# A change to a kernel

A Trainium2 kernel in Tile for eight cores. Each change is traced through the code before it is run; then its result is given, and at the end why.

## The inputs

From the reference program:

~~~python
kernel_name = 'mk_decoder_postln_d1_seqx_r4_d88e9d'
~~~

The reference program's inputs, by name, type and shape, before any split over the cores:

~~~text
x: bfloat16 [4, 512, 256]
ctx_1024: bfloat16 [4, 64, 256]
L0_attn_wq: bfloat16 [256, 256]
L0_attn_wk: bfloat16 [256, 256]
L0_attn_wv: bfloat16 [256, 256]
L0_attn_wo: bfloat16 [256, 256]
L0_xattn_wq: bfloat16 [256, 256]
L0_xattn_bq: bfloat16 [256]
L0_xattn_wk: bfloat16 [256, 256]
L0_xattn_bk: bfloat16 [256]
L0_xattn_wv: bfloat16 [256, 256]
L0_xattn_bv: bfloat16 [256]
L0_xattn_wo: bfloat16 [256, 256]
L0_xattn_bo: bfloat16 [256]
L0_ffn_router_w: bfloat16 [256, 8]
L0_ffn_router_b: bfloat16 [8]
L0_ffn_w1: bfloat16 [8, 256, 256]
L0_ffn_b1: bfloat16 [8, 256]
L0_ffn_w2: bfloat16 [8, 256, 256]
L0_ffn_b2: bfloat16 [8, 256]
~~~

## The kernel

This version passes the check below. Parts that the changes do not touch are left out, as marked.

~~~python
import ml_dtypes
import numpy as np
import concourse.bass as bass
import concourse.tile as tile
from concourse import mybir
F32 = mybir.dt.float32
BF16 = mybir.dt.bfloat16
ALU = mybir.AluOpType
AF = mybir.ActivationFunctionType
AX = mybir.AxisListType
PSUM = bass.MemoryType.PSUM
NEG = -30000.0
PICKED = -1.0e30
def input_shard_spec():
    return {
        "x": (("core_a", "core_b"), None, None),
        "ctx_1024": (("core_a", "core_b"), None, None),
        "L0_attn_wq": ("hbm", None),
        "L0_attn_wk": ("hbm", None),
        "L0_attn_wv": ("hbm", None),
    }
C_ID, C_CT, C_M1, C_M2, C_TRI, C_IOTA, C_RA, C_MB, C_MC, C_SB, C_SC, C_TROW = (
    0, 128, 256, 384, 512, 640, 768, 774, 779, 797, 809, 817)
C_I64 = 817 + 512
C_NI64 = C_I64 + 128
C_N = C_NI64 + 128
def _constants():
    k = np.arange(128)[:, None]
    q = np.arange(128)[None, :]
    cb = np.zeros((128, C_N), np.float32)
    cb[:, C_ID:C_ID + 128] = k == q
    cb[:, C_CT:C_CT + 128] = np.where(k > q, NEG, 0.0)
    lt = (k < q).astype(np.float32)
    cb[:, C_M1:C_M1 + 128] = np.where(k == q, -1024.0, 1.0 - lt)
    cb[:, C_M2:C_M2 + 128] = np.where(k == q, -2048.0, 2 * lt)
    cb[:, C_TRI:C_TRI + 128] = lt
    cb[:, C_IOTA:C_IOTA + 128] = q + 1
    cb[:, C_RA:C_RA + 6] = [1, -1, 0, 2, 1, 0]
    for j in range(4):
        r = 32 * j + 16
        cb[r, C_MB] = 4
        cb[r + 1, C_MB] = 512
        cb[r + 2, C_MB + 1 + j] = 4
        for g in range(2):
            cb[r, C_MC + 9 * g] = 4
            cb[r + 1, C_MC + 9 * g] = 512
            cb[r + 2, C_MC + 9 * g + 1 + 4 * g + j] = 4
    cb[:12, C_SB:C_SB + 12] = lt[:12, :12]
    cb[:8, C_SC:C_SC + 8] = lt[:8, :8]
    cb[:, C_TROW:C_TROW + 512] = np.repeat(np.arange(4), 128)
    cb[:, C_NI64:C_NI64 + 128] = np.where(k == q, -64.0, 0.0)
    cb[:, C_I64:C_I64 + 128] = np.where(k == q, 64.0, 0.0)
    cf = np.zeros((128, 512 + 128 + 16), np.float32)
    cf[:, :512] = np.arange(512)
    cf[:, 512:640] = np.eye(128)
    cf[:, 640:656] = np.repeat(np.arange(4) * 128, 4)
    qp = np.zeros((128, 4, 8, 32), np.float32)
    qp[:, :, :, 16] = np.arange(128)[:, None, None]
    qp[:, :, :, 17] = np.arange(4)[None, :, None]
    qp[:, :, :, 18] = 1
    return cb.astype(ml_dtypes.bfloat16), cf, qp.astype(ml_dtypes.bfloat16).reshape(128, 1024)
def kernel(tc, ins, outs):
    nc = tc.nc
# ... lines 64 to 67 left out
    with (
        tc.tile_pool(name="const", bufs=1) as cpool,
        tc.tile_pool(name="wts", bufs=1) as wpool,
        tc.tile_pool(name="acts", bufs=1) as apool,
        tc.tile_pool(name="work", bufs=2) as work,
        tc.tile_pool(name="ab", bufs=2, space=PSUM) as psab,
        tc.tile_pool(name="ps", bufs=2, space=PSUM) as ps,
        tc.tile_pool(name="pst", bufs=1, space=PSUM) as pst,
        tc.tile_pool(name="pso", bufs=1, space=PSUM) as pso,
    ):
        cbn, cfn, qpn = _constants()
        cb = cpool.tile([128, C_N], BF16, name="cb")
        cf = cpool.tile([128, 656], F32, name="cf")
        q_pad = apool.tile([128, 4, 8, 32], BF16, name="q_pad")
        ident = cb[:, C_ID:C_ID + 128]
        identf = cf[:, 512:640]
        ones = cpool.tile([128, 512], BF16, name="ones")
        nc.vector.memset(ones[:], 1.0)
        nhalf = cpool.tile([128, 2], F32, name="nhalf")
        nc.vector.memset(nhalf[:], -0.5)
        gm = cpool.tile([128, 8], F32, name="gm")
        nc.gpsimd.memset(gm[:], 1.0)
        nc.gpsimd.affine_select(gm[:], gm[:], pattern=[[-16, 8]], compare_op=ALU.is_ge, fill=0.0, base=0, channel_multiplier=1)
        nc.gpsimd.affine_select(gm[:], gm[:], pattern=[[16, 8]], compare_op=ALU.is_ge, fill=0.0, base=15, channel_multiplier=-1)
        oh8 = cpool.tile([8, 8, 128], BF16, name="oh8")
        nc.gpsimd.memset(oh8[:], 0.0)
        nc.gpsimd.affine_select(oh8[:], oh8[:], pattern=[[-1, 8], [0, 128]], compare_op=ALU.not_equal, fill=1.0, base=0, channel_multiplier=1)
        oh16 = cpool.tile([16, 16, 64], BF16, name="oh16")
        nc.gpsimd.memset(oh16[:], 0.0)
        nc.gpsimd.affine_select(oh16[:], oh16[:], pattern=[[-1, 16], [0, 64]], compare_op=ALU.not_equal, fill=1.0, base=0, channel_multiplier=1)
        isz = cpool.tile([128, 1], F32, name="isz")
        x_bf = apool.tile([128, 4, 256], BF16, name="x_bf")
# ... lines 100 to 102 left out
        w3 = wpool.tile([128, 3, 256], BF16, name="w3")
        for i, n in enumerate(("wq", "wk", "wv")):
            (nc.scalar, nc.sync, nc.scalar)[i].dma_start(w3[:, i, :], ins["L0_attn_" + n][:, :])
        nc.gpsimd.dma_start(q_pad[:].rearrange("p t h d -> p (t h d)"), nc.inline_tensor(qpn, name="const_qp")[:, :])
        nc.scalar.dma_start(cb[:, 128:], cbd[:, 128:])
        nc.gpsimd.dma_start(cf[:], nc.inline_tensor(cfn, name="const_f")[:, :])
        x_own = apool.tile([128, 2, 256], BF16, name="x_own")
        nc.sync.dma_start(x_own[:], ins["x"][0, bass.ds(half * 256, 256), :].rearrange("(t p) c -> p t c", p=128))
        wo = wpool.tile([128, 2, 256], BF16, name="wo")
        nc.sync.dma_start(wo[:], ins["L0_attn_wo"][:].rearrange("(t p) c -> p t c", p=128))
        xw = {}
        for n in ("wq", "wk", "wv", "wo"):
            xw[n] = wpool.tile([128, 2, 256], BF16, name="x" + n)
            nc.sync.dma_start(xw[n][:], ins["L0_xattn_" + n].rearrange("(t p) c -> p t c", p=128))
        ctx_bf = apool.tile([64, 256], BF16, name="ctx_bf")
        nc.sync.dma_start(ctx_bf[:], ins["ctx_1024"][0])
        bq = wpool.tile([128, 2], BF16, name="bq")
        bk = wpool.tile([128, 2], BF16, name="bk")
        nc.gpsimd.dma_start(bq[:], ins["L0_xattn_bq"][:].rearrange("(t p) -> p t", p=128))
        nc.gpsimd.dma_start(bk[:], ins["L0_xattn_bk"][:].rearrange("(t p) -> p t", p=128))
        bv = wpool.tile([1, 256], BF16, name="bv")
        bo = wpool.tile([1, 256], BF16, name="bo")
        nc.gpsimd.dma_start(bv[:], ins["L0_xattn_bv"][:].unsqueeze(0))
        nc.gpsimd.dma_start(bo[:], ins["L0_xattn_bo"][:].unsqueeze(0))
        rw = wpool.tile([128, 2, 8], BF16, name="rw")
        nc.gpsimd.dma_start(rw[:], ins["L0_ffn_router_w"][:].rearrange("(t p) e -> p t e", p=128))
        rb = wpool.tile([1, 8], BF16, name="rb")
        nc.gpsimd.dma_start(rb[:], ins["L0_ffn_router_b"][:].unsqueeze(0))
        b1 = wpool.tile([128, 8, 2], BF16, name="b1")
        nc.gpsimd.dma_start(b1[:], ins["L0_ffn_b1"][:].rearrange("e (t p) -> p e t", p=128))
        b2 = wpool.tile([8, 256], BF16, name="b2")
        nc.gpsimd.dma_start(b2[:], ins["L0_ffn_b2"][:, :])
        w1 = wpool.tile([128, 8, 2, 256], BF16, name="w1")
        w2 = wpool.tile([128, 8, 2, 256], BF16, name="w2")
        def transpose_to(dst, srcs, p=128):
            pt = pst.tile([128, len(srcs), 128], BF16, name="pt", tag="pt")
            for i, s in enumerate(srcs):
                nc.tensor.transpose(pt[:, i, :p], s, ident[:p, :p])
            nc.any.tensor_copy(dst, pt[:, :, :p])
        xT = apool.tile([128, 2, 512], BF16, name="xT")
        w3T = wpool.tile([128, 2, 3, 128], BF16, name="w3T")
        with tc.high_priority():
            ptx = psab.tile([128, 2, 4, 128], BF16, name="ptx", tag="ab")
            ptw = psab.tile([128, 2, 3, 128], BF16, name="ptw", tag="ab")
# ... lines 147 to 156 left out
        k_pad = apool.tile([128, 4, 8, 32], BF16, name="k_pad")
        v_aug = apool.tile([128, 4, 8, 17], BF16, name="v_aug")
        qTm = apool.tile([128, 8, 512], BF16, name="qTm", tag="bigB")
        kT = apool.tile([128, 2, 512], BF16, name="kT")
# ... lines 161 to 164 left out
        sA_all = apool.tile([128, 8, 1024], BF16, name="sA_all")
        sE_all = apool.tile([128, 8, 512], BF16, name="sE_all")
# ... lines 167 to 172 left out
        sC = [apool.tile([128, 2, 256], BF16, name=f"sC{i}") for i in range(4)]
        misc = pso.tile([128, 512], F32, name="misc")
        def keep_warm(n, after):
            for _ in range(n):
                nc.tensor.matmul(misc[:], ident, after, start=True, stop=True)
        y_all = apool.tile([128, 4, 24, 16], BF16, name="y_all")
        a_all = apool.tile([128, 4, 24, 16], F32, name="a_all", tag="bigD")
        with tc.high_priority():
            pqs = []
            for u in range(2):
                pq = psab.tile([128, 2, 512], F32, name="pq", tag="ab")
# ... lines 184 to 192 left out
        top_all = apool.tile([128, 4, 24, 8], F32, name="top_all")
        def top2(ts, lo, n):
            for t in ts:
                for f in range(lo, lo + n):
                    nc.vector.max(top_all[:, t, f, :], a_all[:, t, f, :])
        def wT(src, name):
            dst = wpool.tile([128, 2, 256], BF16, name=name)
            pt = pst.tile([128, 2, 2, 128], BF16, name="pt", tag="pt")
            for c in range(2):
                for t in range(2):
                    nc.tensor.transpose(pt[:, c, t, :], src[:, t, c * 128:(c + 1) * 128], ident)
            nc.any.tensor_copy(dst[:].rearrange("p c (t k) -> p c t k", t=2), pt[:])
            return dst
        xwT = {n: wT(xw[n], "xT" + n) for n in ("wq", "wk", "wv", "wo")}
        ctxT = apool.tile([128, 2, 64], BF16, name="ctxT")
        transpose_to(ctxT[:], [ctx_bf[:, c * 128:(c + 1) * 128] for c in range(2)], p=64)
        bqf = wpool.tile([128, 2], F32, name="bqf")
        bkf = wpool.tile([128, 2], F32, name="bkf")
        nc.vector.tensor_copy(bqf[:], bq[:])
        nc.vector.tensor_scalar(bkf[:], bk[:], 0.25, None, ALU.mult)
        kbd = apool.tile([128, 2, 8, 64], BF16, name="kbd")
        for d in range(2):
            pk = ps.tile([128, 512], F32, name="pk", tag="ps")
            for c in range(2):
                nc.tensor.matmul(pk[:, :64], xwT["wk"][:, c, d * 128:(d + 1) * 128], ctxT[:, c, :], start=(c == 0), stop=(c == 1))
            k2 = work.tile([128, 64], F32, name="k2")
            nc.scalar.activation(k2[:], pk[:, :64], AF.Identity, bias=bkf[:, d:d + 1], scale=0.25)
            nc.gpsimd.tensor_tensor(kbd[:, d], k2[:].unsqueeze(1).to_broadcast([128, 8, 64]), gm[:].unsqueeze(2).to_broadcast([128, 8, 64]), ALU.mult)
        vbd = apool.tile([128, 8, 2, 17], BF16, name="vbd")
# ... lines 222 to 224 left out
        pv = ps.tile([128, 512], F32, name="pv", tag="ps")
# ... lines 226 to 234 left out
        rwf = wpool.tile([128, 2, 8], F32, name="rwf")
        rbf = wpool.tile([1, 8], F32, name="rbf")
        b1f = wpool.tile([128, 8, 2], F32, name="b1f")
# ... lines 238 to 240 left out
        rank_row = nc.inline_tensor(np.array([[1.0] * 8] + [[0.0] * 8] * 7, dtype="float32"), name="is_rank0")
        flag = apool.tile([8, 1], F32, name="flag")
        nc.sync.dma_start(flag[:], rank_row[bass.ds(pid, 1), :].rearrange("a p -> p a"))
        qs = apool.tile([128, 4, 8], F32, name="qs")
        with tc.high_priority():
            for u in range(2):
                t0 = 2 * u
                top2((t0, t0 + 1), 0, 16)
                keep = work.tile([128, 2, 16, 16], BF16, name="keep")
# ... lines 250 to 252 left out
        def transposed_qk(g):
            ptk = (psab if g == 0 else pst).tile([128, 4, 128], BF16, name="ptk", tag="ab" if g == 0 else "pt")
# ... lines 255 to 258 left out
            ptq = (ps if g == 0 else pst).tile([128, 4, 128], BF16, name="ptq", tag="ps" if g == 0 else "pt")
# ... lines 260 to 272 left out
        late = work.tile([128, 1], F32, name="late")
# ... lines 274 to 277 left out
        keepv = work.tile([128, 4, 8, 16], BF16, name="keepv")
        nc.vector.tensor_tensor(keepv[:], a_all[:, :, 16:24], top_all[:, :, 16:24, 1:2].to_broadcast([128, 4, 8, 16]), ALU.is_ge)
        nc.vector.tensor_tensor(v_aug[:, :, :, 0:16], y_all[:, :, 16:24], keepv[:], ALU.mult)
        km = apool.tile([128, 8], F32, name="km")
        nc.vector.tensor_tensor(qs[:], top_all[:, :, 0:8, 0], top_all[:, :, 0:8, 1], ALU.add)
        nc.vector.tensor_reduce(km[:], top_all[:, :, 8:16, 0].rearrange("p t h -> p h t"), AX.X, ALU.max)
        pk8 = ps.tile([128, 512], F32, name="pk8", tag="ps")
        nc.tensor.transpose(pk8[:8, :128], km[:], identf)
        kmx = apool.tile([8, 1], F32, name="kmx")
        nc.vector.tensor_reduce(kmx[:], pk8[:8, :128], AX.X, ALU.max)
        kdiag = apool.tile([8, 8], F32, name="kdiag")
        nc.vector.tensor_scalar(kdiag[:], identf[:8, :8], kmx[:], None, ALU.mult)
        onef = cpool.tile([128, 128], F32, name="onef")
        nc.vector.memset(onef[:], 1.0)
        pkb = ps.tile([128, 512], F32, name="pkb", tag="ps")
        nc.tensor.matmul(pkb[:, :8], onef[0:8, :], kdiag[:], start=True, stop=True)
        bound = apool.tile([128, 4, 8], F32, name="bound")
        nc.vector.tensor_tensor(bound[:], qs[:], pkb[:, :8].unsqueeze(1).to_broadcast([128, 4, 8]), ALU.mult)
        ones128 = ones[:, 0:128]
        eps = cpool.tile([128, 2], F32, name="eps")
        nc.gpsimd.memset(eps[:, 0:1], -1e-30)
        nc.gpsimd.memset(eps[:, 1:2], 1e-30)
        mone = cpool.tile([128, 4], F32, name="mone")
        nc.gpsimd.memset(mone[:], -1.0)
        m64 = cpool.tile([128, 1], F32, name="m64")
        nc.gpsimd.memset(m64[:], -64.0)
        i64 = cb[:, C_I64:C_I64 + 128]
        ni64 = cb[:, C_NI64:C_NI64 + 128]
        causal_t = cb[:, C_CT:C_CT + 128]
        o_own = apool.tile([128, 4, 128], BF16, name="o_own")
        cnt = [misc[:, 32 * g:32 * g + 32].rearrange("p (t h x) -> p t h x", t=4, h=4) for g in range(2)]
        pos = [misc[:, 64 + 68 * i:132 + 68 * i].rearrange("p (t d) -> p t d", t=4) for i in range(4)]
        hard = apool.tile([128, 2, 4, 4], BF16, name="hard")
        state = {}
        def scores(pr, masked):
            pc = ps.tile([128, 2, 256], F32, name="pc", tag="ps")
            for i in range(2):
                h = 2 * pr + i
                g = h // 4
                pa = psab.tile([128, 1024], F32, name="pa", tag="ab")
                for c, dst in ((0, pa[:, 0:512]), (1, pa[:, 512:896]), (3, pa[:, 896:1024]), (2, pc[:, i, :])):
                    nc.tensor.matmul(dst, kT[:, g, c * 128:(c + 1) * 128], qTm[:, h, c * 128:512], start=(c < 2 or (c == 2 and i == 0)), stop=False, skip_group_check=True)
                    nc.tensor.matmul(dst[:, 0:128], ident, causal_t, start=False, stop=True, skip_group_check=True)
                if masked:
                    nc.tensor.matmul(pa[:, 512:1024], i64, sA[h][:, 512:1024], start=False, stop=True, skip_group_check=True)
                    nc.tensor.matmul(pa[:, 0:512], ni64, sR[h][:], start=False, stop=True, skip_group_check=True)
                yield i, h, pa
            if masked:
                nc.tensor.matmul(pc[:].rearrange("p a b -> p (a b)"), i64, sC[pr][:].rearrange("p a b -> p (a b)"), start=False, stop=True, skip_group_check=True)
            yield 2, None, pc
        sR = {}
        def rank(pr):
            for i in range(2):
                h = 2 * pr + i
                rk = ps.tile([128, 512], F32, name="rk", tag="ps")
                nc.tensor.matmul(rk[:], cb[:, C_M1:C_M1 + 128], sA[h][:, 0:512], start=True, stop=False)
                nc.tensor.matmul(rk[:], cb[:, C_M2:C_M2 + 128], sE[h], start=False, stop=False)
                nc.tensor.matmul(rk[:, 128:512], ones128, sA[h][:, 512:896], start=False, stop=False)
                nc.tensor.matmul(rk[:, 384:512], ones128, sA[h][:, 896:1024], start=False, stop=False)
                nc.tensor.matmul(rk[:, 256:512], ones128, sC[pr][:, i, :], start=False, stop=False)
                nc.tensor.matmul(rk[:], ones128, cb[:, C_TROW:C_TROW + 512], start=False, stop=True)
                sR[h] = work.tile([128, 512], BF16, name="sR", bufs=4)
                nc.scalar.activation(sR[h][:], rk[:], AF.Sign)
        def signs(pr):
            for i, h, p in scores(pr, False):
                if i < 2:
                    nc.scalar.activation(sA[h][:, 64:1024], p[:, 64:1024], AF.Sign, bias=eps[:, 0:1])
                    nc.vector.tensor_scalar(sE[h][:, 64:512], p[:, 64:512], 0.0, 0.5, ALU.is_ge, ALU.subtract)
                else:
                    nc.scalar.activation(sC[pr][:], p[:], AF.Sign, bias=eps[:, 0:1])
        def exps(pr):
            eC = work.tile([128, 2, 256], BF16, name="eC")
            eA = []
            for i, h, p in scores(pr, True):
                if i < 2:
                    e = work.tile([128, 1024], BF16, name="eA", bufs=4)
                    nc.scalar.activation(e[:], p[:], AF.Exp, bias=m64[:])
                    eA.append(e)
                else:
                    nc.scalar.activation(eC[:], p[:], AF.Exp, bias=m64[:])
            state[pr] = (eA, eC)
        def chunk(a, c_, i, c, t):
            if c == 0:
                return a[:, 128 * t:128 * t + 128]
            if c == 1:
                return a[:, 512 + 128 * (t - 1):512 + 128 * t]
            if c == 3:
                return a[:, 896:1024]
            return c_[:, i, 128 * (t - 2):128 * (t - 1)]
        def count(pr):
            for i in range(2):
                h = 2 * pr + i
                g, j = h // 4, h % 4
                for t in range(4):
                    dst = cnt[g][:, t, j, :]
                    nc.tensor.matmul(dst, sA[h][:, 128 * t:128 * t + 128], cb[:, C_RA:C_RA + 2], start=True, stop=False)
                    nc.tensor.matmul(dst, sE[h][:, 128 * t:128 * t + 128], cb[:, C_RA + 2:C_RA + 4], start=False, stop=(t == 0))
                    for c in range(1, t + 1):
                        nc.tensor.matmul(dst, chunk(sA[h], sC[pr], i, c, t), cb[:, C_RA + 4:C_RA + 6], start=False, stop=(c == t))
        def finish(pr):
            eA, eC = state.pop(pr)
            for i in range(2):
# ... lines 380 to 382 left out
                for t in range(4):
                    for c in range(t + 1):
                        nc.tensor.matmul(po[:, t, :], chunk(pA, eC, i, c, t), v_aug[:, c, h, :], start=(c == 0), stop=(c == t))
                pos_ = work.tile([128, 4, 17], F32, name="pos_")
                nc.scalar.activation(pos_[:], po, AF.Copy)
                rd = work.tile([128, 4], F32, name="rd")
                nc.gpsimd.tensor_tensor(rd[:], pos_[:, :, 16], mone[:], ALU.pow)
                nc.gpsimd.tensor_tensor(o_own[:, :, 16 * h:16 * h + 16], pos_[:, :, 0:16], rd[:].unsqueeze(2).to_broadcast([128, 4, 16]), ALU.mult)
        def flags(g):
            ct = work.tile([128, 4, 4], F32, name="ct")
            fl = work.tile([128, 4, 4], F32, name="fl")
            f2 = work.tile([128, 4, 4], F32, name="f2")
            bd = cf[:, 640:656].rearrange("p (t h) -> p t h", t=4)
            nc.vector.tensor_tensor(ct[:], cnt[g][:, :, :, 0], bd, ALU.add)
            nc.vector.tensor_tensor(fl[:], cnt[g][:, :, :, 1], ct[:], ALU.add)
            nc.vector.tensor_scalar(fl[:], fl[:], 0.0, None, ALU.is_lt)
            nc.vector.scalar_tensor_tensor(fl[:], ct[:], 0.0, fl[:], ALU.is_gt, ALU.max)
            nc.vector.tensor_scalar(f2[:], bound[:, :, 4 * g:4 * g + 4], 312.0, None, ALU.is_gt)
            nc.vector.tensor_tensor(hard[:, g], fl[:], f2[:], ALU.max)
        def search(name, H, n, heads, kcols, tri_c, groups, pst, tg, pst2, tg2):
            nk = kcols // 128
            pp = pst.tile([128, 512], F32, name="pp", tag=tg)
            nc.tensor.matmul(pp[:n, 0:1], H, ones[:, 0:1], start=True, stop=True)
            tot = work.tile([n, 128], BF16, name="tot" + name)
            nc.vector.tensor_copy(tot[:], pp[:n, 0:1].to_broadcast([n, 128]))
            pp2 = pst.tile([128, 512], F32, name="pp2", tag=tg)
            nc.tensor.matmul(pp2[:, :n], cb[:, C_TRI:C_TRI + 128], H, start=True, stop=False)
            nc.tensor.matmul(pp2[:, :n], tot[:], cb[:n, tri_c:tri_c + n], start=False, stop=True)
            slot = work.tile([128, n], BF16, name="slot" + name)
            nc.vector.scalar_tensor_tensor(slot[:], pp2[:, :n], 1.0, H, ALU.add, ALU.mult)
            G = work.tile([128, n, 128], BF16, name="G" + name, bufs=1)
            nc.vector.tensor_tensor(G[:], cb[:, C_IOTA:C_IOTA + 128].unsqueeze(1).to_broadcast([128, n, 128]), slot[:].unsqueeze(2).to_broadcast([128, n, 128]), ALU.is_equal)
            yield
            ng = len(groups)
            ph = pst.tile([128, 2, 128], F32, name="phq", tag=tg)
            for gi, g in enumerate(groups):
                for j in range(4):
                    cols = [(i, t) for i, (t, h) in enumerate(heads) if h == 4 * g + j]
                    for a, (i, t) in enumerate(cols):
                        nc.tensor.matmul(ph[32 * j:32 * j + 32, gi, :], q_pad[:, t, 4 * g + j, :], G[:, i, :], start=(a == 0), stop=(a == len(cols) - 1))
            qh = work.tile([128, 2, 128], BF16, name="qh" + name)
            nc.scalar.activation(qh[:, :ng], ph[:, :ng], AF.Copy, scale=0.25)
            nh = 4 * ng
            mc = C_MB if ng == 1 else C_MC
            pm_ = pst.tile([128, 512], F32, name="pmeta", tag=tg)
            for gi in range(ng):
                nc.tensor.matmul(pm_[:, :1 + nh], qh[:, gi, :], cb[:, mc + 9 * gi:mc + 9 * gi + 1 + nh], start=(gi == 0), stop=(gi == ng - 1))
            meta = work.tile([128, 9], F32, name="meta" + name)
            nc.vector.tensor_copy(meta[:, :1 + nh], pm_[:, :1 + nh])
            qb = work.tile([128, 1], F32, name="qb" + name)
            nc.vector.tensor_scalar(qb[:], meta[:, 0:1], 1e25, 5e24, ALU.mult, ALU.add)
            ramp = work.tile([128, kcols], F32, name="ramp" + name, bufs=1)
            nc.scalar.activation(ramp[:, :kcols], cf[:, :kcols], AF.Identity, bias=qb[:], scale=-1e25)
            psh = pst.tile([128, 512], F32, name="psh", tag=tg)
            for gi, g in enumerate(groups):
                nc.tensor.matmul(psh[:, :kcols], qh[:, gi, :], kT[:, g, :kcols], start=(gi == 0), stop=(gi == ng - 1))
            s = work.tile([128, kcols], F32, name="s" + name, bufs=1)
            nc.vector.tensor_tensor(s[:, :kcols], psh[:, :kcols], ramp[:, :kcols], ALU.min)
            yield
            buf = work.tile([128, kcols], F32, name="buf" + name, bufs=1)
            top = work.tile([128, 8, 8], F32, name="top" + name)
            for r in range(8):
                src = s if r == 0 else buf
                nc.vector.max(top[:, r, :], src[:, :kcols])
                nc.vector.match_replace(buf[:, :kcols], top[:, r, :], src[:, :kcols], PICKED)
                if r == 0:
                    nm = work.tile([128, 1], F32, name="nm" + name)
                    nc.vector.tensor_scalar(nm[:], top[:, 0, 0:1], -1.0, None, ALU.mult)
                    p = work.tile([128, kcols], BF16, name="p" + name, bufs=1)
                    nc.scalar.activation(p[:, :kcols], s[:, :kcols], AF.Exp, bias=nm[:])
                if r % 2 == 1:
                    yield
            den = work.tile([128, 1], F32, name="den" + name)
            pm = work.tile([128, kcols], BF16, name="pm" + name, bufs=1)
            nc.vector.scalar_tensor_tensor(pm[:, :kcols], buf[:, :kcols], PICKED * 0.5, p[:, :kcols], ALU.is_lt, ALU.mult, accum_out=den[:])
            pt = pst2.tile([128, 4, 128], BF16, name="pt", tag=tg2)
            for c in range(nk):
                nc.tensor.transpose(pt[:, c, :], pm[:, c * 128:(c + 1) * 128], ident)
            pmT = work.tile([128, 4, 128], BF16, name="pmT" + name, bufs=1)
            nc.scalar.activation(pmT[:, :nk], pt[:, :nk], AF.Copy)
            hs = work.tile([128, 8], F32, name="hs" + name)
            nc.vector.reciprocal(den[:], den[:])
            nc.vector.tensor_scalar(hs[:, :nh], meta[:, 1:1 + nh], den[:], None, ALU.mult)
            pv = pst2.tile([128, 8, 16], F32, name="pvh", tag=tg2)
            h0 = 4 * groups[0]
            for c in range(nk):
                nc.tensor.matmul(pv[:, :nh, :], pmT[:, c, :], v_aug[:, c, h0:h0 + nh, 0:16], start=(c == 0), stop=(c == nk - 1))
            oh_ = work.tile([128, 8, 16], BF16, name="oh" + name)
            nc.vector.tensor_tensor(oh_[:, :nh, :], pv[:, :nh, :], hs[:, :nh].unsqueeze(2).to_broadcast([128, nh, 16]), ALU.mult)
            sc = work.tile([128, kcols], BF16, name="sc" + name, bufs=1)
            nc.gpsimd.tensor_scalar(sc[:, :kcols], cf[:, :kcols], meta[:, 0:1], None, ALU.is_equal)
            pad = pst2.tile([128, 4, 8, 16], F32, name="pad", tag=tg2)
            for t in sorted({t for t, _ in heads}):
                nc.tensor.matmul(pad[:, t, :nh, :], sc[:, 128 * t:128 * t + 128], oh_[:, :nh, :], start=True, stop=True)
            hm_ = hard[:].bitcast(mybir.dt.uint16)
            for g in groups:
                for t in sorted({t for t, _ in heads}):
                    gi = 4 * (g - groups[0])
                    nc.vector.copy_predicated(
                        o_own[:, t, 64 * g:64 * g + 64].rearrange("p (h d) -> p h d", h=4),
                        hm_[:, g, t, :].unsqueeze(2).to_broadcast([128, 4, 16]),
                        pad[:, t, gi:gi + 4, :])
            yield
        def step(*its):
            for it in its:
                next(it, None)
        hB = [[(t, 4 * g + j) for t in (1, 2, 3) for j in range(4)] for g in range(2)]
        hC = [(0, h) for h in range(8)]
        nc.vector.tensor_copy(w1[:, 0, 0, 0:1], kT[:, 0, 0:1])
        nc.vector.tensor_copy(w2[:, 0, 0, 0:1], kT[:, 0, 0:1])
        nc.sync.dma_start(w1[:], ins["L0_ffn_w1"][:].rearrange("e (t p) h -> p e t h", p=128))
        nc.sync.dma_start(w2[:], ins["L0_ffn_w2"][:].rearrange("e (t p) h -> p e t h", p=128))
        signs(0)
        transposed_qk(1)
        signs(1)
        count(0)
        count(1)
        flags(0)
        sB0 = search("B0", hard[:, 0, 1:4, :].rearrange("p t h -> p (t h)"), 12, hB[0], 512, C_SB, (0,), pst, "pt", pst, "pt")
        step(sB0)
        signs(2)
        step(sB0)
        signs(3)
        count(2)
        count(3)
        flags(1)
        sB1 = search("B1", hard[:, 1, 1:4, :].rearrange("p t h -> p (t h)"), 12, hB[1], 512, C_SB, (1,), pst, "pt", ps, "ps")
        hardC = apool.tile([128, 8], BF16, name="hardC")
        nc.vector.tensor_copy(hardC[:].rearrange("p (g h) -> p g h", g=2), hard[:, :, 0, :])
        sC_ = search("Cx", hardC[:], 8, hC, 128, C_SC, (0, 1), pst, "pt", pst, "pt")
        step(sB1)
        step(sB1)
# ... lines 515 to 517 left out
        for pr in range(4):
# ... lines 519 to 521 left out
            finish(pr)
        for it in (sB0, sC_, sB1):
            for _ in range(8):
                step(it)
        oT_own = apool.tile([128, 512], BF16, name="oT_own")
        transpose_to(oT_own[:].rearrange("p (t k) -> p t k", t=4), [o_own[:, t, :] for t in range(4)])
        oT_all = apool.tile([128, 8, 512], BF16, name="oT_all", tag="bigB")
        with tc.collective(replica_groups=[list(range(8))], shared_outs=[oT_all[:]], sems=1) as cc:
            inc = cc.remote_dma_broadcast_einops(oT_all[:], oT_own[:], remote_sem=cc.sems[0], repeat="R p f -> S p R f")
            cc.wait_inc(cc.sems[0], inc, acquire=[oT_all[:]])
        oT = apool.tile([128, 2, 256], BF16, name="oT")
# ... lines 533 to 536 left out
        def layernorm(y, dst, dst2=None):
            st = work.tile([128, 6], F32, name="st")
            mv = work.tile([128, 2], F32, name="mv")
            nc.vector.bn_stats(st[:], y)
            nc.vector.bn_aggr(mv[:], st[:])
            rs = work.tile([128, 1], F32, name="rs")
            nc.vector.tensor_scalar(rs[:], mv[:, 1:2], 1e-5, None, ALU.add)
            nc.gpsimd.tensor_tensor(rs[:], rs[:], nhalf[:, 0:1], ALU.pow)
            nc.vector.tensor_scalar(dst, y, mv[:, 0:1], rs[:], ALU.subtract, ALU.mult)
            if dst2 is not None:
                nc.vector.tensor_scalar(dst2, y, mv[:, 0:1], rs[:], ALU.subtract, ALU.mult)
        x1 = apool.tile([128, 2, 256], F32, name="x1")
        x1b = apool.tile([128, 2, 256], BF16, name="x1b")
        keep_warm(9, oT_own[:])
        for t in range(2):
            pa = ps.tile([128, 512], F32, name="pa1", tag="ps")
            for c in range(2):
                nc.tensor.matmul(pa[:, :256], oT[:, c, t * 128:(t + 1) * 128], woT[:, c, :], start=(c == 0), stop=(c == 1))
            y1 = work.tile([128, 256], F32, name="y1")
# ... lines 556 to 558 left out
        x1T = apool.tile([128, 2, 256], BF16, name="x1T")
        pt1 = pst.tile([128, 2, 2, 128], BF16, name="pt1", tag="pt")
# ... lines 561 to 565 left out
        q2T = apool.tile([128, 2, 256], BF16, name="q2T")
        for d in range(2):
            pq2 = ps.tile([128, 512], F32, name="pq2", tag="ps")
# ... lines 569 to 574 left out
        m2T = apool.tile([16, 256], BF16, name="m2T")
        ptm = pst.tile([128, 2, 128], BF16, name="ptm", tag="pt")
        for t in range(2):
            psr = psab.tile([128, 2, 512], F32, name="psr", tag="ab")
            for d in range(2):
                nc.tensor.matmul(psr[:, d, :], q2T[:, d, t * 128:(t + 1) * 128], kbd[:, d].rearrange("p a b -> p (a b)"), start=True, stop=True)
            mx = work.tile([128, 16], F32, name="mx")
            for d in range(2):
                nc.vector.tensor_reduce(mx[:, 8 * d:8 * d + 8], psr[:, d, :].rearrange("p (a b) -> p a b", a=8), AX.X, ALU.max)
            mb = work.tile([128, 16], BF16, name="mb")
# ... lines 585 to 588 left out
        p2 = apool.tile([128, 8, 256], BF16, name="p2", tag="bigC")
        for pr2 in range(4):
            psc = (psab if pr2 % 2 == 0 else ps).tile([128, 2, 256], F32, name="psc", tag=("ab", "ps")[pr2 % 2])
# ... lines 592 to 597 left out
        o2 = apool.tile([128, 2, 256], BF16, name="o2")
        po2s = [pool_.tile([128, 16, 17], F32, name="po2", tag=tag_) for pool_, tag_ in ((psab, "ab"), (ps, "ps"))]
# ... lines 600 to 602 left out
        o2T = apool.tile([128, 2, 256], BF16, name="o2T")
        pt2 = pst.tile([128, 2, 2, 128], BF16, name="pt2", tag="pt")
        keep_warm(3, p2[:, 6:8].rearrange("p a b -> p (a b)"))
        for t in range(2):
            rd2 = work.tile([128, 16], F32, name="rd2")
# ... lines 608 to 613 left out
        x2 = apool.tile([128, 2, 256], F32, name="x2")
        for t in range(2):
            pa = ps.tile([128, 512], F32, name="pa2", tag="ps")
# ... lines 617 to 619 left out
            y1 = work.tile([128, 256], F32, name="y1")
# ... lines 621 to 623 left out
        x2Tf = apool.tile([128, 2, 256], F32, name="x2Tf")
        x2T = apool.tile([128, 2, 256], BF16, name="x2T")
        ptf = psab.tile([128, 2, 256], F32, name="ptf", tag="ab")
# ... lines 627 to 633 left out
        pl = ps.tile([128, 2, 8], F32, name="pl", tag="ps")
        t8 = apool.tile([128, 2, 8], F32, name="t8")
# ... lines 636 to 641 left out
        df = apool.tile([128, 2], F32, name="df")
        nc.vector.tensor_tensor(df[:], t8[:, :, 1], t8[:, :, 0], ALU.subtract)
        e2 = apool.tile([128, 2], F32, name="e2")
        nc.scalar.activation(e2[:], df[:], AF.Exp)
        gl = apool.tile([128, 2], F32, name="gl")
        nc.scalar.activation(gl[:], e2[:], AF.Gelu)
        g12 = apool.tile([128, 2, 2], F32, name="g12")
        oh = apool.tile([128, 2, 2, 8], F32, name="oh")
# ... lines 650 to 655 left out
        wm = apool.tile([128, 2, 8], F32, name="wm")
        nc.vector.tensor_tensor(wm[:], oh[:, 0], oh[:, 1], ALU.add)
        wmb = apool.tile([128, 2, 8], BF16, name="wmb")
        nc.vector.tensor_scalar(wmb[:], wm[:], 320.0, None, ALU.min)
        sums_p = ps.tile([8, 2], F32, name="sums_p", tag="ps")
# ... lines 661 to 663 left out
        sums = apool.tile([8, 2], F32, name="sums")
        nc.vector.tensor_copy(sums[:], sums_p[:])
        wmT = [apool.tile([8, 256], BF16, name=f"wmT{i}") for i in range(2)]
        def mask_rows(i):
            ptw_ = pst.tile([128, 2, 128], BF16, name="ptw_", tag="pt")
            for t in range(2):
                nc.tensor.transpose(ptw_[:8, t, :], wmb[:, t, :], ident)
            nc.vector.tensor_copy(wmT[i][:].rearrange("p (t k) -> p t k", t=2), ptw_[:8])
        mask_rows(0)
        all_sums = apool.tile([8, 8, 2], F32, name="all_sums")
# ... lines 674 to 676 left out
        pf = [ps.tile([128, 512], F32, name=f"pf{t}", tag="ps") for t in range(2)]
        hms, wbs = {}, {}
        def mask_bc(e):
            pb = pst.tile([128, 2, 256], F32, name="pb", tag="pt")
            for i in range(2):
                nc.tensor.matmul(pb[:, i, :], oh8[:, e + i, :], wmT[1 if e == 0 else 0][:], start=True, stop=True)
            wbs[e] = work.tile([128, 2, 256], BF16, name="wb", bufs=4)
            (nc.scalar.copy if e == 2 else nc.vector.tensor_copy)(wbs[e][:], pb[:])
        def expert_in(e):
            xin = work.tile([128, 2, 2, 256], BF16, name="xin", tag="eA", bufs=4)
            for i in range(2):
                nc.vector.tensor_tensor(xin[:, i], x2T[:], wbs[e][:, i, :].unsqueeze(1).to_broadcast([128, 2, 256]), ALU.mult)
            ph = psab.tile([128, 2, 2, 256], F32, name="ph", tag="ab")
            hh = work.tile([128, 2, 2, 256], BF16, name="hh")
            hms[e] = work.tile([128, 2, 2, 256], BF16, name="hmt", tag="eA", bufs=4)
# ... lines 692 to 698 left out
        def expert_out(e):
            for t in range(2):
                tk = slice(t * 128, (t + 1) * 128)
                for i in range(2):
                    for hc in range(2):
                        nc.tensor.matmul(pf[t][:, :256], hms[e][:, i, hc, tk], w2[:, e + i, hc, :], start=(e == 2 and i == 0 and hc == 0), stop=(e == 0 and i == 1 and hc == 1))
# ... lines 705 to 710 left out
        tot = apool.tile([8, 2], F32, name="tot")
# ... lines 712 to 724 left out
        fin = [apool.tile([128, 256], BF16, name=f"fin{t}") for t in range(2)]
        every = [apool.tile([128, 8, 256], BF16, name=f"every{t}", tag=("bigC", "bigD")[t]) for t in range(2)]
        for t in range(2):
            y1 = work.tile([128, 256], F32, name="y1")
# ... lines 729 to 740 left out
~~~

## The check

Each version is built for the chip and then run in the instruction-level simulator with its race detector on. The run must end, and the outputs must be finite and agree with the reference within bounds. A version can fail by a data race, a semaphore race, a deadlock, NaN or inf, wrong values, a read of memory that it has not written, or a refusal by the build. The simulator fills memory that was never written with NaN and refuses most reads of bytes that still belong to an earlier tile. Tile gives a tile its slot at its first write; tiles of one tag take their slots in the order in which the code first writes them, while other ready work may be reordered; a deadlock over slots is found when the kernel is built. The race detector takes semaphore waits and drains, with what follows from them, as order. Queue order serves between TensorE's matmuls and transposes, except in the row-tile case below; on another engine it does not order a compute instruction's write after an earlier compute instruction's read, whatever the distance. It also counts as data races, when nothing orders them, two engines on one PSUM bank and 32-partition quadrant, reads included; two matmuls from different row tiles of one tiling mode into one bank and quadrant; and two Pool instructions in which different Q7 cores both read or both write the same 16 partitions, the cores being counted from each operand's start partition. A wait on an engine's compute instruction covers its earlier compute instructions. Most reads of SBUF or PSUM bytes last written under another tensor's name are refused, padding included.

## Change 1, to the kernel above

~~~diff
--- before.py
+++ after.py
@@ -10,7 +10,11 @@
 AX = mybir.AxisListType
 PSUM = bass.MemoryType.PSUM
 NEG = -30000.0
-PICKED = -1.0e30
+PICKED = -1.0e37
+BIG = 1.0e30
+DROP_B = 40
+DROP_C = 32
+SLOTS = 128
 def input_shard_spec():
     return {
         "x": (("core_a", "core_b"), None, None),
@@ -20,8 +24,8 @@
         "L0_attn_wv": ("hbm", None),
     }
 C_ID, C_CT, C_M1, C_M2, C_TRI, C_IOTA, C_RA, C_MB, C_MC, C_SB, C_SC, C_TROW = (
-    0, 128, 256, 384, 512, 640, 768, 774, 779, 797, 809, 817)
-C_I64 = 817 + 512
+    0, 128, 256, 384, 512, 640, 768, 774, 780, 798, 810, 818)
+C_I64 = 818 + 512
 C_NI64 = C_I64 + 128
 C_N = C_NI64 + 128
 def _constants():
@@ -38,22 +42,24 @@
     cb[:, C_RA:C_RA + 6] = [1, -1, 0, 2, 1, 0]
     for j in range(4):
         r = 32 * j + 16
-        cb[r, C_MB] = 4
-        cb[r + 1, C_MB] = 512
-        cb[r + 2, C_MB + 1 + j] = 4
+        cb[r, C_MB] = -4
+        cb[r + 1, C_MB] = -512
+        cb[r + 2, C_MB + 1 + j] = -4
+        cb[r + 3, C_MB + 5] = -2
         for g in range(2):
-            cb[r, C_MC + 9 * g] = 4
-            cb[r + 1, C_MC + 9 * g] = 512
-            cb[r + 2, C_MC + 9 * g + 1 + 4 * g + j] = 4
+            cb[r, C_MC + 9 * g] = -4
+            cb[r + 1, C_MC + 9 * g] = -512
+            cb[r + 2, C_MC + 9 * g + 1 + 4 * g + j] = -4
     cb[:12, C_SB:C_SB + 12] = lt[:12, :12]
     cb[:8, C_SC:C_SC + 8] = lt[:8, :8]
     cb[:, C_TROW:C_TROW + 512] = np.repeat(np.arange(4), 128)
     cb[:, C_NI64:C_NI64 + 128] = np.where(k == q, -64.0, 0.0)
     cb[:, C_I64:C_I64 + 128] = np.where(k == q, 64.0, 0.0)
-    cf = np.zeros((128, 512 + 128 + 16), np.float32)
+    cf = np.zeros((128, 512 + 128 + 16 + 512), np.float32)
     cf[:, :512] = np.arange(512)
     cf[:, 512:640] = np.eye(128)
     cf[:, 640:656] = np.repeat(np.arange(4) * 128, 4)
+    cf[:, 656:] = 511 - np.arange(512)
     qp = np.zeros((128, 4, 8, 32), np.float32)
     qp[:, :, :, 16] = np.arange(128)[:, None, None]
     qp[:, :, :, 17] = np.arange(4)[None, :, None]
@@ -77,7 +83,7 @@
     ):
         cbn, cfn, qpn = _constants()
         cb = cpool.tile([128, C_N], BF16, name="cb")
-        cf = cpool.tile([128, 656], F32, name="cf")
+        cf = cpool.tile([128, 1168], F32, name="cf")
         q_pad = apool.tile([128, 4, 8, 32], BF16, name="q_pad")
         ident = cb[:, C_ID:C_ID + 128]
         identf = cf[:, 512:640]
@@ -95,7 +101,9 @@
         oh16 = cpool.tile([16, 16, 64], BF16, name="oh16")
         nc.gpsimd.memset(oh16[:], 0.0)
         nc.gpsimd.affine_select(oh16[:], oh16[:], pattern=[[-1, 16], [0, 64]], compare_op=ALU.not_equal, fill=1.0, base=0, channel_multiplier=1)
-        isz = cpool.tile([128, 1], F32, name="isz")
+        lr = cpool.tile([128, 1], F32, name="lr")
+        nc.gpsimd.memset(lr[:], 1.0)
+        nc.gpsimd.affine_select(lr[:], lr[:], pattern=[[0, 1]], compare_op=ALU.is_ge, fill=0.0, base=-64 - DROP_C, channel_multiplier=1)
         x_bf = apool.tile([128, 4, 256], BF16, name="x_bf")
         cbd = nc.inline_tensor(cbn, name="const_bf")
         nc.scalar.dma_start(cb[:, :128], cbd[:, :128])
@@ -307,7 +315,8 @@
         o_own = apool.tile([128, 4, 128], BF16, name="o_own")
         cnt = [misc[:, 32 * g:32 * g + 32].rearrange("p (t h x) -> p t h x", t=4, h=4) for g in range(2)]
         pos = [misc[:, 64 + 68 * i:132 + 68 * i].rearrange("p (t d) -> p t d", t=4) for i in range(4)]
-        hard = apool.tile([128, 2, 4, 4], BF16, name="hard")
+        hb = apool.tile([128, 2, 2, 4, 4], BF16, name="hb")
+        hard, bad = hb[:, 0], hb[:, 1]
         state = {}
         def scores(pr, masked):
             pc = ps.tile([128, 2, 256], F32, name="pc", tag="ps")
@@ -391,14 +400,20 @@
         def flags(g):
             ct = work.tile([128, 4, 4], F32, name="ct")
             fl = work.tile([128, 4, 4], F32, name="fl")
-            f2 = work.tile([128, 4, 4], F32, name="f2")
             bd = cf[:, 640:656].rearrange("p (t h) -> p t h", t=4)
             nc.vector.tensor_tensor(ct[:], cnt[g][:, :, :, 0], bd, ALU.add)
             nc.vector.tensor_tensor(fl[:], cnt[g][:, :, :, 1], ct[:], ALU.add)
+            nc.vector.tensor_scalar(hard[:, g, 1:4], ct[:, 1:4], 0.0, None, ALU.is_gt)
             nc.vector.tensor_scalar(fl[:], fl[:], 0.0, None, ALU.is_lt)
-            nc.vector.scalar_tensor_tensor(fl[:], ct[:], 0.0, fl[:], ALU.is_gt, ALU.max)
-            nc.vector.tensor_scalar(f2[:], bound[:, :, 4 * g:4 * g + 4], 312.0, None, ALU.is_gt)
-            nc.vector.tensor_tensor(hard[:, g], fl[:], f2[:], ALU.max)
+            nc.vector.scalar_tensor_tensor(hard[:, g, 0], ct[:, 0], 0.0, fl[:, 0], ALU.is_gt, ALU.max)
+            nc.gpsimd.tensor_copy(q_pad[:, 1:4, 4 * g:4 * g + 4, 19], ct[:, 1:4])
+            tb = work.tile([128, 4, 4], F32, name="tb")
+            nc.gpsimd.tensor_scalar(tb[:], bound[:, :, 4 * g:4 * g + 4], 312.0, None, ALU.is_gt)
+            t2 = work.tile([128, 4, 4], F32, name="t2")
+            nc.gpsimd.tensor_scalar(t2[:, 1:4], ct[:, 1:4], 2.0 * DROP_B, None, ALU.is_gt)
+            nc.gpsimd.tensor_tensor(t2[:, 1:4], t2[:, 1:4], fl[:, 1:4], ALU.add)
+            nc.gpsimd.tensor_scalar(t2[:, 0], hard[:, g, 0], lr[:], None, ALU.mult)
+            nc.gpsimd.tensor_tensor(bad[:, g], tb[:], t2[:], ALU.add)
         def search(name, H, n, heads, kcols, tri_c, groups, pst, tg, pst2, tg2):
             nk = kcols // 128
             pp = pst.tile([128, 512], F32, name="pp", tag=tg)
@@ -421,40 +436,54 @@
                     for a, (i, t) in enumerate(cols):
                         nc.tensor.matmul(ph[32 * j:32 * j + 32, gi, :], q_pad[:, t, 4 * g + j, :], G[:, i, :], start=(a == 0), stop=(a == len(cols) - 1))
             qh = work.tile([128, 2, 128], BF16, name="qh" + name)
-            nc.scalar.activation(qh[:, :ng], ph[:, :ng], AF.Copy, scale=0.25)
+            nc.scalar.activation(qh[:, :ng], ph[:, :ng], AF.Copy, scale=-0.25)
             nh = 4 * ng
+            nm_ = nh + 2 - ng
             mc = C_MB if ng == 1 else C_MC
             pm_ = pst.tile([128, 512], F32, name="pmeta", tag=tg)
             for gi in range(ng):
-                nc.tensor.matmul(pm_[:, :1 + nh], qh[:, gi, :], cb[:, mc + 9 * gi:mc + 9 * gi + 1 + nh], start=(gi == 0), stop=(gi == ng - 1))
+                nc.tensor.matmul(pm_[:, :nm_], qh[:, gi, :], cb[:, mc + 9 * gi:mc + 9 * gi + nm_], start=(gi == 0), stop=(gi == ng - 1))
             meta = work.tile([128, 9], F32, name="meta" + name)
-            nc.vector.tensor_copy(meta[:, :1 + nh], pm_[:, :1 + nh])
-            qb = work.tile([128, 1], F32, name="qb" + name)
-            nc.vector.tensor_scalar(qb[:], meta[:, 0:1], 1e25, 5e24, ALU.mult, ALU.add)
-            ramp = work.tile([128, kcols], F32, name="ramp" + name, bufs=1)
-            nc.scalar.activation(ramp[:, :kcols], cf[:, :kcols], AF.Identity, bias=qb[:], scale=-1e25)
+            nc.vector.tensor_copy(meta[:, :nm_], pm_[:, :nm_])
+            rev = cf[:, 656 + 512 - kcols:656 + 512]
             psh = pst.tile([128, 512], F32, name="psh", tag=tg)
             for gi, g in enumerate(groups):
-                nc.tensor.matmul(psh[:, :kcols], qh[:, gi, :], kT[:, g, :kcols], start=(gi == 0), stop=(gi == ng - 1))
+                nc.tensor.matmul(psh[:, :kcols], qh[:, gi, :], kT[:, g, :kcols][:, ::-1], start=(gi == 0), stop=(gi == ng - 1))
             s = work.tile([128, kcols], F32, name="s" + name, bufs=1)
-            nc.vector.tensor_tensor(s[:, :kcols], psh[:, :kcols], ramp[:, :kcols], ALU.min)
+            p = work.tile([128, kcols], BF16, name="p" + name, bufs=1)
+            msk = work.tile([128, 40], F32, name="msk" + name)
+            if ng == 1:
+                rounds = DROP_B // 8
+                mm = work.tile([128, kcols], F32, name="mm" + name, bufs=1)
+                nc.gpsimd.tensor_scalar(mm[:], rev, meta[:, 0:1], -2.0, ALU.is_gt, ALU.mult)
+                sg = work.tile([128, kcols], F32, name="sg" + name, bufs=1)
+                nc.scalar.activation(sg[:], psh[:, :kcols], AF.Sign, bias=eps[:, 0:1], scale=-1.0)
+                nc.gpsimd.tensor_tensor(sg[:], sg[:], mm[:], ALU.add)
+                nc.vector.tensor_scalar(msk[:, :DROP_B], cf[:, :DROP_B], meta[:, nm_ - 1:nm_], -3e38, ALU.is_ge, ALU.mult)
+                nc.scalar.activation(p[:], psh[:, :kcols], AF.Exp, scale=-1.0)
+                nc.vector.scalar_tensor_tensor(s[:], sg[:], BIG, psh[:, :kcols], ALU.mult, ALU.min)
+            else:
+                rounds = DROP_C // 8
+                qb = work.tile([128, 1], F32, name="qb" + name)
+                nc.vector.tensor_scalar(qb[:], meta[:, 0:1], 1e28, 5e27, ALU.mult, ALU.add)
+                ramp = work.tile([128, kcols], F32, name="ramp" + name, bufs=1)
+                nc.scalar.activation(ramp[:], rev, AF.Identity, bias=qb[:], scale=-1e28)
+                nc.vector.tensor_scalar(msk[:, :DROP_C], cf[:, 63:63 + DROP_C], meta[:, 0:1], -3e38, ALU.is_ge, ALU.mult)
+                nc.scalar.activation(p[:], psh[:, :kcols], AF.Exp, scale=-1.0)
+                nc.vector.tensor_tensor(s[:], psh[:, :kcols], ramp[:], ALU.min)
             yield
             buf = work.tile([128, kcols], F32, name="buf" + name, bufs=1)
-            top = work.tile([128, 8, 8], F32, name="top" + name)
-            for r in range(8):
+            top = work.tile([128, 5, 8], F32, name="top" + name)
+            for r in range(rounds):
                 src = s if r == 0 else buf
-                nc.vector.max(top[:, r, :], src[:, :kcols])
-                nc.vector.match_replace(buf[:, :kcols], top[:, r, :], src[:, :kcols], PICKED)
-                if r == 0:
-                    nm = work.tile([128, 1], F32, name="nm" + name)
-                    nc.vector.tensor_scalar(nm[:], top[:, 0, 0:1], -1.0, None, ALU.mult)
-                    p = work.tile([128, kcols], BF16, name="p" + name, bufs=1)
-                    nc.scalar.activation(p[:, :kcols], s[:, :kcols], AF.Exp, bias=nm[:])
-                if r % 2 == 1:
-                    yield
+                nc.vector.max(top[:, r, :], src[:])
+                nc.vector.tensor_tensor(top[:, r, :], top[:, r, :], msk[:, 8 * r:8 * r + 8], ALU.add)
+                nc.vector.match_replace(buf[:], top[:, r, :], src[:], PICKED)
+            yield
             den = work.tile([128, 1], F32, name="den" + name)
             pm = work.tile([128, kcols], BF16, name="pm" + name, bufs=1)
-            nc.vector.scalar_tensor_tensor(pm[:, :kcols], buf[:, :kcols], PICKED * 0.5, p[:, :kcols], ALU.is_lt, ALU.mult, accum_out=den[:])
+            nc.vector.scalar_tensor_tensor(pm[:][:, ::-1], buf[:], -1e24, p[:], ALU.is_gt, ALU.mult, accum_out=den[:])
+            nc.vector.tensor_scalar(den[:], den[:], 1e-37, None, ALU.max)
             pt = pst2.tile([128, 4, 128], BF16, name="pt", tag=tg2)
             for c in range(nk):
                 nc.tensor.transpose(pt[:, c, :], pm[:, c * 128:(c + 1) * 128], ident)
@@ -474,7 +503,7 @@
             pad = pst2.tile([128, 4, 8, 16], F32, name="pad", tag=tg2)
             for t in sorted({t for t, _ in heads}):
                 nc.tensor.matmul(pad[:, t, :nh, :], sc[:, 128 * t:128 * t + 128], oh_[:, :nh, :], start=True, stop=True)
-            hm_ = hard[:].bitcast(mybir.dt.uint16)
+            hm_ = hb[:].bitcast(mybir.dt.uint16)[:, 0]
             for g in groups:
                 for t in sorted({t for t, _ in heads}):
                     gi = 4 * (g - groups[0])
@@ -523,6 +552,54 @@
         for it in (sB0, sC_, sB1):
             for _ in range(8):
                 step(it)
+        pfb = pst.tile([128, 512], F32, name="pfb", tag="pt")
+        nc.tensor.matmul(pfb[0:1, 0:64], ones[:, 0:1], hb[:].rearrange("p a g t h -> p (a g t h)"), start=True, stop=True)
+        acc = apool.tile([1, 4], F32, name="acc")
+        fb = pfb[0:1, 0:64].rearrange("p (a g t h) -> p a g t h", a=2, g=2, t=4)
+        dmy = work.tile([1, 32], F32, name="dmy")
+        d12 = dmy[:, 0:12].rearrange("p (t h) -> p t h", t=3)
+        nc.scalar.activation(d12, fb[:, 0, 0, 1:4], AF.Copy, accum_out=acc[:, 0:1])
+        nc.scalar.activation(d12, fb[:, 0, 1, 1:4], AF.Copy, accum_out=acc[:, 1:2])
+        nc.scalar.activation(dmy[:, 0:8].rearrange("p (g h) -> p g h", g=2), fb[:, 0, :, 0], AF.Copy, accum_out=acc[:, 2:3])
+        nc.scalar.activation(dmy[:], pfb[0:1, 32:64], AF.Copy, scale=1000.0, accum_out=acc[:, 3:4])
+        nc.gpsimd.tensor_scalar(acc[:], acc[:], SLOTS + 0.5, None, ALU.is_gt)
+        nc.gpsimd.tensor_tensor(acc[:, 0:2], acc[:, 0:2], acc[:, 2:4], ALU.add)
+        need = apool.tile([1, 1], mybir.dt.int32, name="need")
+        nc.gpsimd.tensor_tensor(acc[:, 2:3], acc[:, 0:1], acc[:, 1:2], ALU.add)
+        nc.gpsimd.tensor_copy(need[:], acc[:, 2:3])
+        too_many = nc.values_load(need[0:1, 0:1], min_val=0, max_val=4, skip_runtime_bounds_check_because="a count, compared only")
+        with tc.If(too_many > 0):
+            for t in range(4):
+                n, nk = 128 * (t + 1), t + 1
+                for h in range(8):
+                    psd = psab.tile([128, 512], F32, name="psd", tag="ab")
+                    nc.tensor.matmul(psd[:, :n], qTm[:, h, 128 * t:128 * t + 128], kT[:, h // 4, :n], start=True, stop=True)
+                    sd = work.tile([128, 512], F32, name="sB0", bufs=1)
+                    nc.vector.tensor_copy(sd[:, :n], psd[:, :n])
+                    nc.gpsimd.affine_select(sd[:, :n], sd[:, :n], pattern=[[-1, n]], compare_op=ALU.is_ge, fill=-BIG, base=128 * t, channel_multiplier=1)
+                    bd_ = work.tile([128, 512], F32, name="bufB0", bufs=1)
+                    td = work.tile([128, 8, 8], F32, name="td")
+                    for r in range(8):
+                        src = sd if r == 0 else bd_
+                        nc.vector.max(td[:, r, :], src[:, :n])
+                        nc.vector.match_replace(bd_[:, :n], td[:, r, :], src[:, :n], PICKED)
+                    nm = work.tile([128, 1], F32, name="nm")
+                    nc.vector.tensor_scalar(nm[:], td[:, 0, 0:1], -1.0, None, ALU.mult)
+                    pd = work.tile([128, 512], BF16, name="pB0", bufs=1)
+                    nc.scalar.activation(pd[:, :n], sd[:, :n], AF.Exp, bias=nm[:])
+                    den = work.tile([128, 1], F32, name="dend")
+                    pmd = work.tile([128, 512], BF16, name="pmB0", bufs=1)
+                    nc.vector.scalar_tensor_tensor(pmd[:, :n], bd_[:, :n], PICKED * 0.5, pd[:, :n], ALU.is_lt, ALU.mult, accum_out=den[:])
+                    nc.vector.reciprocal(den[:], den[:])
+                    ptd = pst.tile([128, 4, 128], BF16, name="ptd", tag="pt")
+                    for c in range(nk):
+                        nc.tensor.transpose(ptd[:, c, :], pmd[:, c * 128:(c + 1) * 128], ident)
+                    pmT = work.tile([128, 4, 128], BF16, name="pmTB0", bufs=1)
+                    nc.scalar.activation(pmT[:, :nk], ptd[:, :nk], AF.Copy)
+                    pvd = ps.tile([128, 512], F32, name="pvd", tag="ps")
+                    for c in range(nk):
+                        nc.tensor.matmul(pvd[:, 0:16], pmT[:, c, :], v_aug[:, c, h, 0:16], start=(c == 0), stop=(c == nk - 1))
+                    nc.vector.tensor_scalar(o_own[:, t, 16 * h:16 * h + 16], pvd[:, 0:16], den[:], None, ALU.mult)
         oT_own = apool.tile([128, 512], BF16, name="oT_own")
         transpose_to(oT_own[:].rearrange("p (t k) -> p t k", t=4), [o_own[:, t, :] for t in range(4)])
         oT_all = apool.tile([128, 8, 512], BF16, name="oT_all", tag="bigB")
~~~

### Trace

1. The hunks in the diff's order.
 - `PICKED`, `BIG`, `DROP_B`, `DROP_C`, `SLOTS`: constants.
 - `C_MC` and later offsets move by one column; `C_MB` becomes six columns wide.
 - `_constants`: signs flip, `cb[r + 3, C_MB + 5] = -2` is new, `cf` grows to 1168 columns.
 - `isz` goes, `lr` [128,1] comes.
 - `hard` becomes half of `hb` [128,2,2,4,4]; `bad` is the other half.
 - `flags`: writes `hard`, `bad` and `q_pad[..., 19]`; tiles `tb`, `t2`.
 - `search`: negated `qh`, width `nm_`, reversed keys, `mm`, `sg`, `msk`, fewer rounds, reversed `pm`.
 - `hm_` now comes from `hb`.
 - Tail: `pfb` (tag "pt"), `acc`, `need`, `values_load`, and a `tc.If` with a dense path on tags "ab", "ps", "pt", "sB0" and others.

2. Constant layout. `C_MB` = 774 to 779 is six columns, `C_MC` = 780 to 797 is two nines, `C_SB` = 798 to 809, `C_SC` = 810 to 817, `C_TROW` = 818, `C_I64` = 1330, `C_N` = 1586. Nothing overlaps. `rev` for kcols 128 is `cf[:, 1040:1168]`, holding 127 down to 0; for 512 it is `cf[:, 656:1168]`, holding 511 down to 0. Both stay inside 1168.

3. Is `lr` right? The expression is p - 96, kept at 1.0 where it is at least 0. Row 96 of tile 0 has 97 keys and needs 33 drops, one over `DROP_C`. The bound agrees.

4. `flags`. The sum `cnt[...,0] + bd` is 2·pos - 128(t+1) + 128t, so `ct` = 2(pos - 64). `hard[:, g, 1:4]` and `hard[:, g, 0]` cover all t; `t2` is written at 1:4 and at 0 before `bad[:, g]` reads it. `hb` is therefore fully written after both groups. The Pool operands are all in SBUF and all start at partition 0, so each core keeps its own 16 partitions.

5. Does the write to `q_pad` column 19 spoil scores? Row 19 of `qh` meets row 19 of `kT`, as rows 16 to 18 already meet theirs. The fill of `k_pad` and part of `transposed_qk` are left out; no fault can be drawn from them. Tile orders this write after the earlier transposes by access tracking.

6. `search`, metadata, by hand. The new line is `nm_ = nh + 2 - ng`.
 - B searches: ng = 1, nh = 4, so `nm_` = 5. The matmul uses `cb[:, 774:779]`: columns 0 to 4, namely query position and four head indicators. The new column `C_MB + 5` = 779 is not included.
 - Cx search: groups (0, 1), ng = 2, nh = 8, so `nm_` = 8. The matmuls use `cb[:, 780:788]` and `cb[:, 789:797]`, columns 0 to 7 of nine. The old width was 1 + nh = 9.

7. What does the short width leave behind in Cx? `meta = work.tile([128, 9], F32, ...)` gets `nc.vector.tensor_copy(meta[:, :nm_], pm_[:, :nm_])`, which writes columns 0 to 7. Later comes `nc.vector.tensor_scalar(hs[:, :nh], meta[:, 1:1 + nh], den[:], None, ALU.mult)`, which with nh = 8 reads columns 1 to 8. Is column 8 written elsewhere? Every other mention of `meta` is a read: `meta[:, 0:1]` for `qb`, `msk`, `mm` and `sc`, and `meta[:, nm_ - 1:nm_]` for `msk`. The tag "metaCx" has only this tile, since `search("Cx", ...)` is created once. Column 8 of `metaCx` is read without ever being written, on all 128 partitions, whatever the data and schedule.

8. Does the Cx search reach that read? Its generator has yields after `G`, after `s`, after the rounds and at the end; the closing `for it in (sB0, sC_, sB1)` steps each eight times, so it runs to the end. The unwritten value would go on into `hs[:, 7]`, `oh_[:, 7, :]` and `pad[:, 0, 7, :]`, where the matmul sums over all 128 slots, and `copy_predicated` would place it for hard rows of head 7.

9. In B, `meta[:, nm_ - 1:nm_]` is column 4, the indicator of head j = 3, instead of the halved `ct` (-0.25·ct times -2). `msk` then frees `i < 0` for j = 0 to 2 and `i < 1` for j = 3, so zero or one positive is dropped where pos - 64 should be. Hard rows in tiles 1 to 3 that the dense path does not replace come out wrong whenever the needed count differs. This depends on hard rows existing.

10. Selection otherwise. In Cx, `ramp` = 1e28(q - rev + 0.5), so causal keys keep the negated score and others fall to -5e27 or below, under the -1e24 cut. `top + msk` reaches at most about -3.1e38 in size, inside fp32. An empty B slot has zero `den`, raised to 1e-37, with a finite reciprocal. Reversal on `kT` and on the `pm` output agree: the last key is met first on ties, which drops the later index.

11. `psh` is read by ScalarE for Sign and Exp and by VectorE for the min. The Trainium skill's PSUM page says two engines on one bank and quadrant collide even as readers; Tile serializes any same-bank pair of engines within a tensor, which closes this. `mm` and `sg` pass between ScalarE, Pool and VectorE as tracked tiles.

12. Tail. `pfb[0:1, 0:64]` is one matmul into one bank, `hb` being complete. ScalarE fills `acc` columns 0 to 3 before Pool reads all four, and Pool never touches PSUM there. In the `If`, t = 0 gives n = 128, a middle t = 2 gives 384, the last gives 512; transposes and copies cover only `nk` blocks. PSUM stays at 4 + 2 + 1 + 1 banks. With one "pt" buffer, `pfb` is last read before `ptd`, so the slot order does not cycle.

13. Space. `cf` adds 2 KiB, `mm` and `sg` for two searches 8 KiB against 4 KiB of removed B ramps, plus small tiles. The growth is modest and the total cannot be formed.

14. Ranking. The fault of step 7 is certain on every schedule: VectorE reads `metaCx` column 8, which no instruction writes. The wrong drop count of step 9 and any NaN in an output are consequences that depend on data or come afterwards. The forecast is a failure by a read of never-written memory.

Verdict before the run: it reads memory that it has not written, or goes out of bounds (chance of passing: 3 in 100).

### Result

The version read memory that it had not written, or went out of bounds.

~~~text
concourse.bass_interp.WorkerFailure: Worker process crashed during simulation: 1 (exit code 1), 2 (exit code 1), 3 (exit code 1), 4 (exit code 1), 5 (exit code 1), 6 (exit code 1), 7 (exit code 1), 8 (exit code 1)
Worker 1 raised RuntimeError: Attempt to read data for sbuf tensor metaCx_886 (id: 113) accessed memory that's partially uninitialized
(The other workers' errors are in this exception's `raised`, and on stderr.)
~~~

## Trying a fix

Step 7 found it: `metaCx_886` is partially uninitialized because `nm_ = nh + 2 - ng` gives 8 for Cx while `hs` reads columns 1 to 8. Step 9's short B width, 5 for 6, is the same slip. A repair must give 9 and 6: `nh + 3 - ng`.

~~~diff
--- before.py
+++ after.py
@@ -439,5 +439,5 @@
             nc.scalar.activation(qh[:, :ng], ph[:, :ng], AF.Copy, scale=-0.25)
             nh = 4 * ng
-            nm_ = nh + 2 - ng
+            nm_ = nh + 3 - ng
             mc = C_MB if ng == 1 else C_MC
             pm_ = pst.tile([128, 512], F32, name="pmeta", tag=tg)
~~~

Cx now copies nine columns, `cb[:, 780:789]` and `cb[:, 789:798]`, so `metaCx` is full before `hs`. B copies six from `cb[:, 774:780]`; its last is -0.25 · -2 · `ct`, the count of positives to drop. No tile grows. The risks left are faults hidden behind the crash: values in `search`, whose row 19 rests on left-out lines, and the `tc.If` with its register load. They weigh less than the clear arithmetic. Chance of passing: 77 in 100.

The patched version passed the check.

The run confirms that the width formula was the fault: the unwritten read is gone and no second fault showed in the simulator; the patched version was not run on a chip. The patch cures the fault and adds no order, and the change keeps all it set out to do. The same line mends the B width, whose effect no run tested alone.

## Why change 1 failed

The rule that decides the case is that a version can fail by a read of memory that it has not written, and this VectorE read is one that is refused; the rule comes from the check. Before the change the copy was `1 + nh` columns wide, columns 0 to `nh`, and `hs` reads columns 1 to `nh`, so every column read had been written.

On a chip (not run) column 8 would hold whatever bytes lay there. They would scale head 7 in `hs`, and through `pad` could reach `o_own` where `copy_predicated` selects a hard row of head 7 in the first query tile, unless the dense path rewrites it. The code settles that this is real harm for such rows.

The trace in hindsight. Steps 6 and 7 decided it, and both hold.

Step 9's second fault, the B drop count read from column 4, is absent from the patched version, where `nm_ - 1` is 5. The failing run does not show it, since the unwritten read ended it.

Step 5 rested on left-out lines for `k_pad`, and so does the try's remark on row 19. The pass of the patched version covers only the inputs of the check, and the printed result does not show whether they took the dense path in the `tc.If`.

To carry over. When a change replaces a slice width by a formula over several configurations, evaluate it for each one and compare the columns written with every later read, including reads that keep the old width expression.
